# Graph message passing, 17-tap convolution, GRU update and layer norm per batch

A Trainium2 kernel in raw Bass, and a series of changes to it. Each change is traced through the code, then its result is given.

The kernel walks B batches, each in eight chunks of 128 nodes, with the first and last batch peeled off and the middle ones in a `Fori` loop over pairs. TensorE forms scores, summed messages, convolutions and gates in four PSUM tensors of two banks each (`ps_s`, `ps_n`, `ps_c`, `ps_m`), with the fp32 matmul operands split into `hi` and `lo` parts. ScalarE applies the activations and makes most `hi` parts, VectorE makes the `hi` parts of the weights and score rows, the `lo` parts, the masks, the blend and the normalisation, Pool takes the inverse square roots, and the sync engine loads and stores. The gates and the layer norm of batch b - 1 run inside the chunks of batch b, and those of the last batch run after the loop. The engines are ordered by explicit semaphores that count upward over the whole run, most waits naming a count worked out from the batch and chunk.

## The inputs

The reference program's inputs, by name, type and shape:

~~~text
x: float32 [8, 1024, 128]
adj: float32 [8, 1024, 1024]
L0_gnn_w_se: float32 [3, 128]
L0_gnn_b_se: float32 [3]
L0_gnn_conv1_w: float32 [128, 128, 1]
L0_gnn_bn1_g: float32 [128]
L0_gnn_bn1_b: float32 [128]
L0_gnn_bn1_m: float32 [128]
L0_gnn_bn1_v: float32 [128]
L0_gnn_conv2_w: float32 [128, 128, 17]
L0_gnn_bn2_g: float32 [128]
L0_gnn_bn2_b: float32 [128]
L0_gnn_bn2_m: float32 [128]
L0_gnn_bn2_v: float32 [128]
L0_gnn_w_msg: float32 [128, 128]
L0_gnn_b_msg: float32 [128]
L0_gnn_w_ih: float32 [384, 256]
L0_gnn_b_ih: float32 [384]
L0_gnn_w_hh: float32 [384, 128]
L0_gnn_b_hh: float32 [384]
~~~

## The kernel

This version passes the check below.

~~~python
from contextlib import ExitStack
import concourse.bass as bass
from concourse import mybir
F32 = mybir.dt.float32
F32R = mybir.dt.float32r
ALU = mybir.AluOpType
ACT = mybir.ActivationFunctionType
AX = mybir.AxisListType
P = 128
TAPS = 17
PAD = TAPS // 2
EPS = 1e-5
KROWS = 16
ROFF = 32
SOFF = 4
BANK = 512
W_C1 = 0
W_MSG = W_C1 + P
W_SE = W_MSG + P
W_HH = W_SE + SOFF
W_IHC = W_HH + 3 * P
W_IHN = W_IHC + 3 * P
W_C2 = W_IHN + 3 * P
W_ALL = W_C2 + TAPS * P
(G1, B1, M1, V1, G2, B2, M2, V2, BI_R, BI_Z, BI_N, BH_R, BH_Z, BH_N) = range(14)
(SC1, SH1, SC2, SH2, HB_R, HB_Z, HB_N) = range(7)
def build(nc, xT, adjT, w_c1, w_msg, w_se, w_hh, w_ih, w_c2, vec, b_msg, b_se, out):
    B, D, N = xT.shape
    NC = N // P
    HALVES = N // BANK
    PAIR = 2
    SLOTS = NC // PAIR
    CPB = 4
    with ExitStack() as ctx:
        def sb(name, shape, dt=F32):
            return ctx.enter_context(nc.sbuf_tensor(name, shape, dt))
        def pb(name, shape):
            return ctx.enter_context(nc.psum_tensor(name, shape, F32))
        def sem(name):
            return ctx.enter_context(nc.semaphore(name))
        w_hi = sb("w_hi", [P, W_ALL], F32R)
        w_lo = sb("w_lo", [P, W_ALL], F32R)
        vecs = sb("vecs", [P, 14])
        dv = sb("dv", [P, 7])
        bmsg = sb("bmsg", [P, NC, P])
        bse = sb("bse", [P, NC, SOFF])
        ident = sb("ident", [P, P])
        bn_var = sb("bn_var", [P, 2])
        neg_half = sb("neg_half", [P, NC])
        adj_ring = sb("adj_ring", [P, SLOTS, PAIR, N])
        x_f = [sb(f"x_f{p}", [P, N]) for p in range(2)]
        x_hi = [sb(f"x_hi{p}", [P, N], F32R) for p in range(2)]
        x_lo = [sb(f"x_lo{p}", [P, N], F32R) for p in range(2)]
        x_gate = sb("x_gate", [P, N])
        h_f = sb("h_f", [P, N])
        h_hi = [sb(f"h_hi{p}", [P, N + 2 * PAD], F32R) for p in range(2)]
        h_lo = [sb(f"h_lo{p}", [P, N + 2 * PAD], F32R) for p in range(2)]
        msg_f = sb("msg_f", [P, N])
        msg_hi = [sb(f"msg_hi{p}", [P, N], F32R) for p in range(2)]
        msg_lo = [sb(f"msg_lo{p}", [P, N], F32R) for p in range(2)]
        a_f = [sb(f"a_f{k}", [P, N]) for k in range(2)]
        a_hi = [sb(f"a_hi{p}", [P, N], F32R) for p in range(2)]
        a_lo = [sb(f"a_lo{p}", [P, N], F32R) for p in range(2)]
        c_tmp = sb("c_tmp", [P, BANK])
        c_f = sb("c_f", [P, BANK])
        c_hi = sb("c_hi", [P, N], F32R)
        c_lo = sb("c_lo", [P, N], F32R)
        n_hi = sb("n_hi", [P, N], F32R)
        n_lo = sb("n_lo", [P, N], F32R)
        score_l = sb("score_l", [KROWS, N], F32R)
        score_r = sb("score_r", [KROWS, N], F32R)
        s_f = sb("s_f", [P, NC, SOFF])
        s_sq = sb("s_sq", [P, NC, SOFF])
        s_norm = sb("s_norm", [P, NC, 1])
        s_aug = sb("s_aug", [P, NC, P])
        gates = sb("gates", [P, max(3 * N, W_ALL)])
        w_f = gates[:, 0:W_ALL]
        g_r = gates[:, 0:N]
        g_z = gates[:, N:2 * N]
        g_n = gates[:, 2 * N:3 * N]
        stats = sb("stats", [P, NC, 6])
        norm_d = sb("norm_d", [P, NC])
        norm_m = sb("norm_m", [P, NC])
        norm_q = sb("norm_q", [P, NC])
        rstd = sb("rstd", [P, NC])
        y_out = sb("y_out", [P, NC, P])
        ps_s = pb("ps_s", [P, N])
        ps_n = pb("ps_n", [P, N])
        ps_c = pb("ps_c", [P, N])
        ps_m = pb("ps_m", [P, N])
        w_first_in = sem("w_first_in"); w_rest_in = sem("w_rest_in"); v_in = sem("v_in"); x_in = sem("x_in"); xg_in = sem("xg_in")
        adj_in = [sem(f"adj_in{q}") for q in range(SLOTS)]
        y_out_free = sem("y_out_free")
        ident_zero = sem("ident_zero"); ident_set = sem("ident_set")
        w_hi_set = sem("w_hi_set"); w_lo_set = sem("w_lo_set"); se_zero = sem("se_zero")
        consts_set = sem("consts_set"); bn_eps = sem("bn_eps"); bn_rstd = sem("bn_rstd")
        dv_step = sem("dv_step"); dv_set = sem("dv_set"); pads_set = sem("pads_set")
        scores_ready = sem("scores_ready"); nmp_done = sem("nmp_done"); conv2_ready = sem("conv2_ready")
        r_ready = sem("r_ready"); z_ready = sem("z_ready"); hn_ready = sem("hn_ready")
        in_ready = sem("in_ready"); conv1_ready = sem("conv1_ready"); msg_ready = sem("msg_ready")
        s_ready = sem("s_ready"); aug_ready = sem("aug_ready"); yT_ready = sem("yT_ready")
        exp_done = sem("exp_done"); a_hi_set = sem("a_hi_set"); x_hi_set = sem("x_hi_set")
        h_f_set = sem("h_f_set"); h_hi_set = sem("h_hi_set"); msg_hi_set = sem("msg_hi_set")
        c_f_set = sem("c_f_set"); c_hi_set = sem("c_hi_set"); n_hi_set = sem("n_hi_set")
        l_set = sem("l_set"); r_act = sem("r_act"); z_act = sem("z_act"); hn_act = sem("hn_act")
        n_act = sem("n_act")
        masked = sem("masked"); a_lo_set = sem("a_lo_set"); x_lo_set = sem("x_lo_set")
        h_lo_set = sem("h_lo_set"); msg_f_set = sem("msg_f_set"); msg_lo_set = sem("msg_lo_set")
        c_tmp_set = sem("c_tmp_set"); c_lo_set = sem("c_lo_set"); n_lo_set = sem("n_lo_set")
        s_f_set = sem("s_f_set"); s_step = sem("s_step"); aug_set = sem("aug_set")
        r_set = sem("r_set"); rn_set = sem("rn_set"); pre_n_set = sem("pre_n_set")
        y_step = sem("y_step"); y_set = sem("y_set"); stats_set = sem("stats_set")
        norm_step = sem("norm_step"); var_set = sem("var_set"); out_set = sem("out_set")
        rstd_set = sem("rstd_set")
        block = ctx.enter_context(nc.Block())
        def runs(eng, batch):
            batch(0, 0, True, False)
            with eng.Fori(0, (B - 2) // 2) as i:
                batch(i * 2 + 1, 1, False, False)
                batch(i * 2 + 2, 0, False, False)
            batch(B - 1, (B - 1) % 2, False, True)
        @block.sync
        def _(sp):
            def load_x(b, p):
                sp.dma_start(x_f[p][:], xT[b]).then_inc(x_in, 16)
            def load_adj(b, q):
                src = adjT[b, q * PAIR * P:(q + 1) * PAIR * P, :].rearrange("(j p) n -> p j n", p=P)
                sp.dma_start(adj_ring[:, q], src).then_inc(adj_in[q], 16)
            load_x(0, 0)
            sp.dma_start(w_f[:, W_C1:W_C1 + P], w_c1).then_inc(w_first_in, 16)
            sp.dma_start(w_f[:, W_MSG:W_MSG + P], w_msg).then_inc(w_first_in, 16)
            sp.dma_start(w_f[:, W_SE:W_SE + 3], w_se).then_inc(w_first_in, 16)
            sp.dma_start(vecs[:], vec).then_inc(v_in, 16)
            for c in range(NC):
                sp.dma_start(bmsg[:, c, :], b_msg.partition_broadcast(P)).then_inc(v_in, 16)
                sp.dma_start(bse[:, c, 0:3], b_se.partition_broadcast(P)).then_inc(v_in, 16)
            sp.dma_start(w_f[:, W_C2:W_ALL], w_c2).then_inc(w_rest_in, 16)
            load_adj(0, 0)
            sp.dma_start(w_f[:, W_HH:W_HH + 3 * P], w_hh).then_inc(w_rest_in, 16)
            sp.dma_start(w_f[:, W_IHC:W_IHC + 3 * P], w_ih[0:P, :]).then_inc(w_rest_in, 16)
            sp.dma_start(w_f[:, W_IHN:W_IHN + 3 * P], w_ih[P:2 * P, :]).then_inc(w_rest_in, 16)
            for q in range(1, SLOTS):
                load_adj(0, q)
            def load_x_gate(g):
                sp.dma_start(x_gate[:], xT[g]).then_inc(xg_in, 16)
            def store(g):
                sp.wait_ge(out_set, g + 1)
                sp.dma_start(out[g].rearrange("(c p) d -> p c d", p=P), y_out[:]).then_inc(y_out_free, 16)
            def batch(b, p, first, last):
                if not last:
                    if first:
                        sp.wait_ge(x_lo_set, 1)
                    else:
                        sp.wait_ge(c_tmp_set, b * HALVES)
                    load_x(b + 1, 1 - p)
                if not first:
                    load_x_gate(b - 1)
                if not last:
                    for q in range(SLOTS):
                        sp.wait_ge(masked, b * NC + PAIR * (q + 1))
                        load_adj(b + 1, q)
                if not first:
                    store(b - 1)
            runs(sp, batch)
            load_x_gate(B - 1)
            store(B - 1)
            sp.wait_ge(y_out_free, 16 * (B + 1))
        @block.tensor
        def _(pe):
            def three(outs, w0, w1, rhs_hi, rhs_lo, first, last):
                w_h, w_l = w_hi[:, w0:w1], w_lo[:, w0:w1]
                for lhs, rhs, k in ((w_h, rhs_hi, 0), (w_h, rhs_lo, 1), (w_l, rhs_hi, 2)):
                    for o, r in zip(outs, rhs):
                        mm = pe.matmul(o, lhs, r, start=(first and k == 0), stop=(last and k == 2))
                return mm
            def banks(t, off=0):
                return [t[:, off + h * BANK:off + (h + 1) * BANK] for h in range(HALVES)]
            def scores(b, c):
                if c == 0:
                    pe.wait_ge(l_set, b + 1)
                    pe.wait_ge(r_set, b + 1)
                else:
                    pe.wait_ge(masked, b * NC + c)
                for o, r in zip(banks(ps_s), banks(score_r)):
                    mm = pe.matmul(o, score_l[:, c * P:(c + 1) * P], r, start=True, stop=True)
                mm.then_inc(scores_ready, 1)
            def sum_messages(b, p, c, first):
                if c == 0:
                    pe.wait_ge(msg_lo_set, b + 1)
                    if not first:
                        pe.wait_ge(n_lo_set, b)
                pe.wait_ge(a_lo_set, b * NC + c + 1)
                m_h, m_l = (t[p][:, c * P:(c + 1) * P] for t in (msg_hi, msg_lo))
                a_h, a_l = banks(a_hi[c % 2]), banks(a_lo[c % 2])
                for lhs, rhs, k in ((m_h, a_h, 0), (m_h, a_l, 1), (m_l, a_h, 2)):
                    for o, r in zip(banks(ps_n), rhs):
                        mm = pe.matmul(o, lhs, r, start=(c == 0 and k == 0), stop=(c == NC - 1 and k == 2))
                mm.then_inc(nmp_done, 1)
            conv_passes = [(k, s) for k in range(TAPS) for s in range(3)]
            parts = NC // HALVES
            per_part = -(-len(conv_passes) // parts)
            def conv2(b, p, c, first):
                half, part = divmod(c, parts)
                if c == 0:
                    pe.wait_ge(h_lo_set, b + 1)
                if part == 0 and not first:
                    pe.wait_ge(c_tmp_set, (b - 1) * HALVES + half + 1)
                for n in range(part * per_part, min((part + 1) * per_part, len(conv_passes))):
                    k, s = conv_passes[n]
                    w = (w_lo if s == 2 else w_hi)[:, W_C2 + k * P:W_C2 + (k + 1) * P]
                    h = (h_lo if s == 1 else h_hi)[p][:, half * BANK + k:half * BANK + k + BANK]
                    mm = pe.matmul(ps_c[:, half * BANK:(half + 1) * BANK], w, h,
                                   start=(n == 0), stop=(n == len(conv_passes) - 1))
                if part == parts - 1:
                    mm.then_inc(conv2_ready, 1)
            def conv1(n, p):
                pe.wait_ge(x_lo_set, n + 1)
                three(banks(ps_m), W_C1, W_C1 + P, banks(x_hi[p]), banks(x_lo[p]),
                      True, True).then_inc(conv1_ready, 1)
            def by_node(n, p, ps, w0, width):
                for c in range(NC):
                    o = ps[:, c * width:(c + 1) * width]
                    for k, (x, w) in enumerate(((x_hi, w_hi), (x_hi, w_lo), (x_lo, w_hi))):
                        mm = pe.matmul(o, x[p][:, c * P:(c + 1) * P], w[:, w0:w0 + width],
                                       start=(k == 0), stop=(k == 2))
                return mm
            def score_operands(n):
                pe.wait_ge(aug_set, n + 1)
                for c in range(NC):
                    mm = pe.transpose(ps_s[:, c * P:(c + 1) * P], s_aug[:, c, :], ident[:])
                mm.then_inc(aug_ready, 1)
            def gate_hn(g, p):
                three(banks(ps_m), W_HH + 2 * P, W_HH + 3 * P, banks(x_hi[p]), banks(x_lo[p]),
                      True, True).then_inc(hn_ready, 1)
            def gate_rz(g, p, j, ready):
                three(banks(ps_m), W_HH + j * P, W_HH + (j + 1) * P, banks(x_hi[p]), banks(x_lo[p]),
                      True, False)
                three(banks(ps_m), W_IHC + j * P, W_IHC + (j + 1) * P, banks(c_hi), banks(c_lo),
                      False, False)
                three(banks(ps_m), W_IHN + j * P, W_IHN + (j + 1) * P, banks(n_hi), banks(n_lo),
                      False, True).then_inc(ready, 1)
            def gate_r(g, p):
                pe.wait_ge(hn_act, g + 1)
                pe.wait_ge(c_lo_set, (g + 1) * HALVES)
                pe.wait_ge(n_lo_set, g + 1)
                gate_rz(g, p, 0, r_ready)
            def gate_z(g, p):
                pe.wait_ge(r_act, g + 1)
                gate_rz(g, p, 1, z_ready)
            def gate_in(g):
                pe.wait_ge(z_act, g + 1)
                three(banks(ps_m), W_IHC + 2 * P, W_IHC + 3 * P, banks(c_hi), banks(c_lo), True, False)
                three(banks(ps_m), W_IHN + 2 * P, W_IHN + 3 * P, banks(n_hi), banks(n_lo),
                      False, True).then_inc(in_ready, 1)
            def turn_y(g):
                pe.wait_ge(y_set, g + 1)
                for c in range(NC):
                    mm = pe.transpose(ps_m[:, c * P:(c + 1) * P], g_r[:, c * P:(c + 1) * P], ident[:])
                mm.then_inc(yT_ready, 1)
            def batch(b, p, first, last):
                for c in range(NC):
                    if c == NC - 1 and not last:
                        pe.wait_ge(s_f_set, b + 2)
                    scores(b, c)
                    if c == 0 and not first:
                        sum_messages(b - 1, 1 - p, NC - 1, False)
                    if not first:
                        if c == 1:
                            gate_hn(b - 1, 1 - p)
                        if c == 2:
                            gate_r(b - 1, 1 - p)
                        if c == 3:
                            gate_z(b - 1, 1 - p)
                        if c == 4:
                            gate_in(b - 1)
                    if c == 5 and not last:
                        if not first:
                            pe.wait_ge(pre_n_set, b)
                        conv1(b + 1, 1 - p)
                    if c == 6 and not last:
                        pe.wait_ge(h_hi_set, b + 2)
                        by_node(b + 1, 1 - p, ps_m, W_MSG, P).then_inc(msg_ready, 1)
                    if c == 7:
                        if not last:
                            pe.wait_ge(msg_f_set, b + 2)
                        if not first:
                            turn_y(b - 1)
                    conv2(b, p, c, first)
                    if c > 0:
                        sum_messages(b, p, c - 1, first)
                    if c == 6 and not last:
                        pe.wait_ge(masked, b * NC + c + 1)
                        by_node(b + 1, 1 - p, ps_s, W_SE, SOFF).then_inc(s_ready, 1)
                    if c == 7 and not last:
                        pe.wait_ge(masked, (b + 1) * NC)
                        score_operands(b + 1)
            pe.wait_ge(ident_set, 1)
            pe.wait_ge(w_lo_set, 1)
            conv1(0, 0)
            pe.wait_ge(h_hi_set, 1)
            by_node(0, 0, ps_m, W_MSG, P).then_inc(msg_ready, 1)
            by_node(0, 0, ps_s, W_SE, SOFF).then_inc(s_ready, 1)
            score_operands(0)
            pe.wait_ge(w_lo_set, 2)
            pe.wait_ge(pads_set, 4)
            pe.wait_ge(msg_f_set, 1)
            runs(pe, batch)
            p = (B - 1) % 2
            sum_messages(B - 1, p, NC - 1, False)
            pe.wait_ge(out_set, B - 1)
            gate_hn(B - 1, p)
            gate_r(B - 1, p)
            gate_z(B - 1, p)
            gate_in(B - 1)
            turn_y(B - 1)
        @block.scalar
        def _(act):
            def exps(b, c):
                act.wait_ge(scores_ready, b * NC + c + 1)
                act.activation(ps_s[:], ps_s[:], ACT.Exp, scale=-1.0).then_inc(exp_done, 1)
            def a_high(b, c, first):
                if not (first and c < 2):
                    act.wait_ge(nmp_done, b * NC + c - 1)
                act.wait_ge(masked, b * NC + c + 1)
                act.copy(a_hi[c % 2][:], a_f[c % 2][:]).then_inc(a_hi_set, 1)
            def x_high(n, p, reused):
                act.wait_ge(x_in, 16 * (n + 1))
                if reused:
                    act.wait_ge(z_ready, n - 1)
                act.copy(x_hi[p][:], x_f[p][:]).then_inc(x_hi_set, 1)
            def h_high(n, p, reused, prev):
                act.wait_ge(conv1_ready, n + 1)
                if prev:
                    act.wait_ge(h_lo_set, n)
                act.activation(h_f[:], ps_m[:], ACT.Relu, bias=dv[:, SH1:SH1 + 1],
                               scale=dv[:, SC1:SC1 + 1]).then_inc(h_f_set, 1)
                if reused:
                    act.wait_ge(conv2_ready, (n - 1) * HALVES)
                act.activation(h_hi[p][:, PAD:PAD + N], ps_m[:], ACT.Relu, bias=dv[:, SH1:SH1 + 1],
                               scale=dv[:, SC1:SC1 + 1]).then_inc(h_hi_set, 1)
            def msg_high(n, p, reused):
                act.wait_ge(msg_f_set, n + 1)
                if reused:
                    act.wait_ge(nmp_done, (n - 1) * NC)
                act.activation(msg_hi[p][:], msg_f[:], ACT.Relu).then_inc(msg_hi_set, 1)
            def left_operand(n):
                act.wait_ge(aug_ready, n + 1)
                act.copy(score_l[:], ps_s[0:KROWS, :]).then_inc(l_set, 1)
            def c_high(n, half, prev):
                act.wait_ge(c_tmp_set, n * HALVES + half + 1)
                if prev or half:
                    act.wait_ge(c_lo_set, n * HALVES + half)
                act.activation(c_f[:], c_tmp[:], ACT.Relu, bias=dv[:, SH2:SH2 + 1]).then_inc(c_f_set, 1)
                if prev:
                    act.wait_ge(in_ready, n)
                act.activation(c_hi[:, half * BANK:(half + 1) * BANK], c_tmp[:], ACT.Relu,
                               bias=dv[:, SH2:SH2 + 1]).then_inc(c_hi_set, 1)
            def n_high(n, prev):
                act.wait_ge(nmp_done, (n + 1) * NC)
                if prev:
                    act.wait_ge(in_ready, n)
                act.copy(n_hi[:], ps_n[:]).then_inc(n_hi_set, 1)
            def act_hn(g):
                act.wait_ge(hn_ready, g + 1)
                act.activation(g_n, ps_m[:], ACT.Identity, bias=dv[:, HB_N:HB_N + 1],
                               scale=0.5).then_inc(hn_act, 1)
            def act_r(g):
                act.wait_ge(r_ready, g + 1)
                act.activation(g_r, ps_m[:], ACT.Tanh, bias=dv[:, HB_R:HB_R + 1],
                               scale=0.5).then_inc(r_act, 1)
            def act_z(g):
                act.wait_ge(z_ready, g + 1)
                act.activation(g_z, ps_m[:], ACT.Tanh, bias=dv[:, HB_Z:HB_Z + 1],
                               scale=0.5).then_inc(z_act, 1)
            def act_n(g):
                act.wait_ge(pre_n_set, g + 1)
                act.activation(g_r, g_r, ACT.Tanh, bias=vecs[:, BI_N:BI_N + 1]).then_inc(n_act, 1)
            def batch(b, p, first, last):
                for c in range(NC):
                    exps(b, c)
                    a_high(b, c, first)
                    if not first:
                        if c == 0:
                            c_high(b - 1, 1, True)
                            n_high(b - 1, True)
                        if c == 1:
                            act_hn(b - 1)
                        if c == 2:
                            act_r(b - 1)
                        if c == 3:
                            act_z(b - 1)
                    if c == 4 and not last:
                        x_high(b + 1, 1 - p, not first)
                    if c == 4 and not first:
                        act_n(b - 1)
                    if c == 5 and not last:
                        h_high(b + 1, 1 - p, not first, True)
                    if c == 6:
                        if not last:
                            msg_high(b + 1, 1 - p, not first)
                        c_high(b, 0, not first)
                    if c == 7 and not last:
                        left_operand(b + 1)
            x_high(0, 0, False)
            act.wait_ge(dv_set, 1)
            h_high(0, 0, False, False)
            msg_high(0, 0, False)
            left_operand(0)
            runs(act, batch)
            c_high(B - 1, 1, True)
            n_high(B - 1, True)
            act_hn(B - 1)
            act_r(B - 1)
            act_z(B - 1)
            act_n(B - 1)
        @block.vector
        def _(dve):
            def mask(b, c, first):
                if not (first and c < 2):
                    dve.wait_ge(a_lo_set, b * NC + c - 1)
                dve.wait_ge(exp_done, b * NC + c + 1)
                if c % PAIR == 0:
                    dve.wait_ge(adj_in[c // PAIR], 16 * (b + 1))
                dve.tensor_tensor(a_f[c % 2][:], ps_s[:], adj_ring[:, c // PAIR, c % PAIR, :],
                                  ALU.mult).then_inc(masked, 1)
            def a_low(b, c):
                dve.wait_ge(a_hi_set, b * NC + c + 1)
                dve.tensor_tensor(a_lo[c % 2][:], a_f[c % 2][:], a_hi[c % 2][:].bitcast(F32),
                                  ALU.subtract).then_inc(a_lo_set, 1)
            def x_low(n, p):
                dve.wait_ge(x_hi_set, n + 1)
                dve.tensor_tensor(x_lo[p][:], x_f[p][:], x_hi[p][:].bitcast(F32),
                                  ALU.subtract).then_inc(x_lo_set, 1)
            def h_low(n, p):
                dve.wait_ge(h_hi_set, n + 1)
                dve.tensor_tensor(h_lo[p][:, PAD:PAD + N], h_f[:], h_hi[p][:, PAD:PAD + N].bitcast(F32),
                                  ALU.subtract).then_inc(h_lo_set, 1)
            def msg_full(n, prev):
                if prev:
                    dve.wait_ge(msg_lo_set, n)
                dve.wait_ge(msg_ready, n + 1)
                dve.tensor_tensor(msg_f[:], ps_m[:], bmsg[:].rearrange("p c d -> p (c d)"),
                                  ALU.add).then_inc(msg_f_set, 1)
            def msg_low(n, p):
                dve.wait_ge(msg_hi_set, n + 1)
                dve.scalar_tensor_tensor(out=msg_lo[p][:], in0=msg_f[:], scalar=0.0,
                                         in1=msg_hi[p][:].bitcast(F32), op0=ALU.max,
                                         op1=ALU.subtract).then_inc(msg_lo_set, 1)
            STEPS = 10
            def score_rows(n, prev):
                def rows(a, z, right=False):
                    o = ROFF if right else 0
                    return s_aug[:, :, o + a:o + z]
                def done(ins, k):
                    ins.then_inc(s_step, 1)
                    return n * STEPS + k
                if prev:
                    dve.wait_ge(aug_set, n)
                dve.wait_ge(s_ready, n + 1)
                dve.tensor_tensor(s_f[:], ps_s[:, 0:NC * SOFF].rearrange("p (c k) -> p c k", c=NC),
                                  bse[:], ALU.add).then_inc(s_f_set, 1)
                dve.wait_ge(s_f_set, n + 1)
                done(dve.tensor_tensor(s_sq[:], s_f[:], s_f[:], ALU.mult), 1)
                at_hi = done(dve.tensor_copy(rows(0, 3).bitcast(F32R), s_f[:, :, 0:3]), 2)
                dve.wait_ge(s_step, at_hi)
                at_norm = done(dve.tensor_reduce(s_norm[:], s_sq[:, :, 0:3], AX.X, ALU.add), 3)
                at_lo = done(dve.tensor_tensor(rows(3, 6).bitcast(F32R), s_f[:, :, 0:3], rows(0, 3),
                                               ALU.subtract), 4)
                dve.wait_ge(s_step, at_norm)
                at_qhi = done(dve.tensor_copy(rows(12, 13).bitcast(F32R), s_norm[:]), 5)
                dve.wait_ge(s_step, at_lo)
                done(dve.tensor_copy(rows(6, 12), rows(0, 6)), 6)
                dve.wait_ge(s_step, at_qhi)
                at_qlo = done(dve.tensor_tensor(rows(13, 14).bitcast(F32R), s_norm[:], rows(12, 13),
                                                ALU.subtract), 7)
                done(dve.tensor_scalar(rows(0, 6, True), rows(0, 6), -2.0, None, ALU.mult), 8)
                done(dve.tensor_scalar(rows(6, 9, True), rows(3, 6), -2.0, None, ALU.mult), 9)
                done(dve.tensor_scalar(rows(9, 12, True), rows(0, 3), -2.0, None, ALU.mult), 10)
                dve.wait_ge(s_step, at_qlo)
                dve.tensor_copy(rows(14, 16, True), rows(12, 14)).then_inc(aug_set, 1)
            def right_operand(n):
                dve.wait_ge(aug_ready, n + 1)
                dve.tensor_copy(score_r[:], ps_s[ROFF:ROFF + KROWS, :]).then_inc(r_set, 1)
            def c_temp(n, p, half):
                dve.wait_ge(conv2_ready, n * HALVES + half + 1)
                cols = slice(half * BANK, (half + 1) * BANK)
                dve.scalar_tensor_tensor(out=c_tmp[:], in0=ps_c[:, cols], scalar=dv[:, SC2:SC2 + 1],
                                         in1=x_f[p][:, cols], op0=ALU.mult,
                                         op1=ALU.add).then_inc(c_tmp_set, 1)
            def c_low(n, half):
                dve.wait_ge(c_hi_set, n * HALVES + half + 1)
                cols = slice(half * BANK, (half + 1) * BANK)
                dve.tensor_tensor(c_lo[:, cols], c_f[:], c_hi[:, cols].bitcast(F32),
                                  ALU.subtract).then_inc(c_lo_set, 1)
            def n_low(n):
                dve.wait_ge(n_hi_set, n + 1)
                dve.tensor_tensor(n_lo[:], ps_n[:], n_hi[:].bitcast(F32), ALU.subtract).then_inc(n_lo_set, 1)
            def reset_n(g):
                dve.wait_ge(r_act, g + 1)
                dve.scalar_tensor_tensor(out=g_n, in0=g_r, scalar=1.0, in1=g_n, op0=ALU.add,
                                         op1=ALU.mult).then_inc(rn_set, 1)
            def pre_n(g):
                dve.wait_ge(in_ready, g + 1)
                dve.wait_ge(rn_set, g + 1)
                dve.tensor_tensor(g_r, ps_m[:], g_n, ALU.add).then_inc(pre_n_set, 1)
            def blend(g):
                dve.wait_ge(n_act, g + 1)
                dve.wait_ge(xg_in, 16 * (g + 1))
                dve.tensor_tensor(g_n, x_gate[:], g_r, ALU.subtract).then_inc(y_step, 1)
                dve.wait_ge(y_step, 3 * g + 1)
                dve.scalar_tensor_tensor(out=g_z, in0=g_z, scalar=1.0, in1=g_n, op0=ALU.add,
                                         op1=ALU.mult).then_inc(y_step, 1)
                dve.wait_ge(y_step, 3 * g + 2)
                dve.scalar_tensor_tensor(out=g_r, in0=g_z, scalar=0.5, in1=g_r, op0=ALU.mult,
                                         op1=ALU.add).then_inc(y_step, 1)
            def add_x(g):
                dve.wait_ge(y_step, 3 * g + 3)
                dve.tensor_tensor(g_r, g_r, x_gate[:], ALU.add).then_inc(y_set, 1)
            NORM_STEPS = 6
            def norm_stats(g):
                dve.wait_ge(yT_ready, g + 1)
                for c in range(NC):
                    ins = dve.bn_stats(stats[:, c, :], ps_m[:, c * P:(c + 1) * P])
                ins.then_inc(stats_set, 1)
                me, qe, mo, qo = (stats[:, :, k] for k in (1, 2, 4, 5))
                half = P // 2
                dve.wait_ge(stats_set, g + 1)
                dve.tensor_tensor(norm_d[:], me, mo, ALU.subtract).then_inc(norm_step, 1)
                dve.tensor_tensor(norm_m[:], me, mo, ALU.add).then_inc(norm_step, 1)
                dve.tensor_tensor(norm_q[:], qe, qo, ALU.add).then_inc(norm_step, 1)
                dve.wait_ge(norm_step, NORM_STEPS * g + 2)
                dve.tensor_tensor(norm_d[:], norm_d[:], norm_d[:], ALU.mult).then_inc(norm_step, 1)
                dve.tensor_scalar(norm_m[:], norm_m[:], 0.5, None, ALU.mult).then_inc(norm_step, 1)
                dve.wait_ge(norm_step, NORM_STEPS * g + 4)
                dve.scalar_tensor_tensor(out=norm_q[:], in0=norm_d[:], scalar=half / 2, in1=norm_q[:],
                                         op0=ALU.mult, op1=ALU.add).then_inc(norm_step, 1)
                dve.wait_ge(norm_step, NORM_STEPS * g + 6)
                dve.tensor_scalar(rstd[:], norm_q[:], 1.0 / P, EPS, ALU.mult, ALU.add).then_inc(var_set, 1)
            def norm_apply(g):
                dve.wait_ge(rstd_set, g + 1)
                dve.wait_ge(y_out_free, 16 * (g + 1))
                for c in range(NC):
                    ins = dve.tensor_scalar(y_out[:, c, :], ps_m[:, c * P:(c + 1) * P],
                                            norm_m[:, c:c + 1], rstd[:, c:c + 1], ALU.subtract, ALU.mult)
                ins.then_inc(out_set, 1)
            def batch(b, p, first, last):
                for c in range(NC):
                    mask(b, c, first)
                    if c == 0 and not first:
                        c_temp(b - 1, 1 - p, 1)
                    a_low(b, c)
                    if not first:
                        if c == 0:
                            c_low(b - 1, 1)
                            n_low(b - 1)
                        if c == 2:
                            reset_n(b - 1)
                    if c == 4 and not last:
                        x_low(b + 1, 1 - p)
                    if not first:
                        if c == 4:
                            pre_n(b - 1)
                        if c == 5:
                            blend(b - 1)
                            add_x(b - 1)
                    if c == 5 and not last:
                        h_low(b + 1, 1 - p)
                    if c == 6:
                        c_temp(b, p, 0)
                        if not last:
                            msg_full(b + 1, True)
                            msg_low(b + 1, 1 - p)
                        c_low(b, 0)
                        if not last:
                            score_rows(b + 1, True)
                    if c == 7:
                        if not first:
                            norm_stats(b - 1)
                        if not last:
                            right_operand(b + 1)
                        if not first:
                            norm_apply(b - 1)
            for p in range(2):
                for t in (h_hi, h_lo):
                    dve.memset(t[p][:, 0:PAD].bitcast(F32), 0.0)
                    dve.memset(t[p][:, PAD + N:].bitcast(F32), 0.0).then_inc(pads_set, 1)
            dve.memset(s_aug[:], 0.0).then_inc(se_zero, 1)
            dve.wait_ge(se_zero, 1)
            dve.memset(s_aug[:, :, 14:16], 1.0)
            dve.memset(s_aug[:, :, ROFF + 12:ROFF + 14], 1.0)
            dve.memset(bse[:, :, 3:4], 0.0)
            dve.memset(w_f[:, W_SE + 3:W_SE + 4], 0.0).then_inc(se_zero, 1)
            dve.memset(y_out[:, 0, :], 0.0).then_inc(y_out_free, 16)
            x_low(0, 0)
            def split_weights(w0, w1, k):
                dve.tensor_copy(w_hi[:, w0:w1], w_f[:, w0:w1]).then_inc(w_hi_set, 1)
                dve.wait_ge(w_hi_set, k)
                dve.tensor_tensor(w_lo[:, w0:w1], w_f[:, w0:w1], w_hi[:, w0:w1].bitcast(F32),
                                  ALU.subtract).then_inc(w_lo_set, 1)
            dve.wait_ge(se_zero, 2)
            dve.wait_ge(w_first_in, 16 * 3)
            split_weights(W_C1, W_SE + SOFF, 1)
            dve.wait_ge(v_in, 16 * (1 + 2 * NC))
            dve.tensor_scalar(bn_var[:], vecs[:, V1:V2 + 1:V2 - V1], EPS, None, ALU.add).then_inc(bn_eps, 1)
            dve.wait_ge(bn_rstd, 1)
            for k, (g, b, m, sc, sh) in enumerate(((G1, B1, M1, SC1, SH1), (G2, B2, M2, SC2, SH2))):
                dve.tensor_tensor(dv[:, sc:sc + 1], vecs[:, g:g + 1], bn_var[:, k:k + 1],
                                  ALU.mult).then_inc(dv_step, 1)
                dve.wait_ge(dv_step, 2 * k + 1)
                dve.tensor_tensor(bn_var[:, k:k + 1], vecs[:, m:m + 1], dv[:, sc:sc + 1],
                                  ALU.mult).then_inc(dv_step, 1)
                dve.wait_ge(dv_step, 2 * k + 2)
                dve.tensor_tensor(dv[:, sh:sh + 1], vecs[:, b:b + 1], bn_var[:, k:k + 1], ALU.subtract)
            dve.tensor_tensor(dv[:, HB_R:HB_Z + 1], vecs[:, BI_R:BI_Z + 1], vecs[:, BH_R:BH_Z + 1],
                              ALU.add).then_inc(dv_step, 1)
            dve.wait_ge(dv_step, 5)
            dve.tensor_scalar(dv[:, HB_R:HB_Z + 1], dv[:, HB_R:HB_Z + 1], 0.5, None, ALU.mult)
            dve.tensor_scalar(dv[:, HB_N:HB_N + 1], vecs[:, BH_N:BH_N + 1], 0.5, None,
                              ALU.mult).then_inc(dv_set, 1)
            h_low(0, 0)
            msg_full(0, False)
            msg_low(0, 0)
            score_rows(0, False)
            right_operand(0)
            dve.wait_ge(w_rest_in, 16 * 4)
            split_weights(W_HH, W_ALL, 2)
            runs(dve, batch)
            c_temp(B - 1, (B - 1) % 2, 1)
            c_low(B - 1, 1)
            n_low(B - 1)
            reset_n(B - 1)
            pre_n(B - 1)
            blend(B - 1)
            add_x(B - 1)
            norm_stats(B - 1)
            norm_apply(B - 1)
        @block.gpsimd
        def _(pool):
            pool.memset(neg_half[:], -0.5).then_inc(consts_set, 1)
            pool.memset(ident[:], 0.0).then_inc(ident_zero, 1)
            pool.wait_ge(ident_zero, 1)
            pool.affine_select(out=ident[:], in_=ident[:], compare_op=ALU.not_equal, fill=1.0, base=0,
                               pattern=[[-1, P]], channel_multiplier=1).then_inc(ident_set, 1)
            pool.wait_ge(consts_set, 1)
            pool.wait_ge(bn_eps, 1)
            pool.tensor_tensor(bn_var[:], bn_var[:], neg_half[:, 0:2], ALU.pow).then_inc(bn_rstd, 1)
            def norm_scale(g):
                pool.wait_ge(var_set, g + 1)
                pool.tensor_tensor(rstd[:], rstd[:], neg_half[:], ALU.pow).then_inc(rstd_set, 1)
            with pool.Fori(0, B) as g:
                norm_scale(g)
_ORDER = ["xT", "adjT", "w_c1", "w_msg", "w_se", "w_hh", "w_ih", "w_c2", "vec", "b_msg", "b_se"]
def kernel(**inputs):
    import numpy as np
    import concourse.bacc as bacc
    from concourse.bass_utils import run_bass_kernel_spmd
    a = {k.replace("L0_gnn_", ""): np.asarray(v) for k, v in inputs.items()}
    d = a["x"].shape[-1]
    arrays = {
        "xT": a["x"].transpose(0, 2, 1),
        "adjT": a["adj"].transpose(0, 2, 1),
        "w_c1": a["conv1_w"][:, :, 0].T,
        "w_msg": a["w_msg"].T,
        "w_se": a["w_se"].T,
        "w_hh": a["w_hh"].T,
        "w_ih": a["w_ih"].T,
        "w_c2": a["conv2_w"].transpose(1, 2, 0).reshape(d, -1),
        "vec": np.stack([a["bn1_g"], a["bn1_b"], a["bn1_m"], a["bn1_v"],
                         a["bn2_g"], a["bn2_b"], a["bn2_m"], a["bn2_v"],
                         *a["b_ih"].reshape(3, d), *a["b_hh"].reshape(3, d)], axis=1),
        "b_msg": a["b_msg"],
        "b_se": a["b_se"],
    }
    arrays = {k: np.ascontiguousarray(v) for k, v in arrays.items()}
    nc = bacc.Bacc("TRN2", target_bir_lowering=False, num_devices=1)
    args = [nc.dram_tensor(f"{n}_in", arrays[n].shape, F32, kind="ExternalInput").ap() for n in _ORDER]
    out = nc.dram_tensor("out", a["x"].shape, F32, kind="ExternalOutput").ap()
    build(nc, *args, out)
    r = run_bass_kernel_spmd(nc, [{f"{n}_in": arrays[n] for n in _ORDER}], core_ids=[0])
    return r.results[0]["out"]
~~~

## The check

Each version is built for the chip and then run in the instruction-level simulator with its race detector on. The run must end, and the outputs must be finite and agree with the reference within bounds. A version can fail by a data race (a PSUM bank conflict among them), a semaphore race, a deadlock, NaN or inf, wrong values, a read of memory that it has not written, or a refusal by the build. The simulator fills memory that was never written with NaN and refuses most reads of bytes that still belong to an earlier tile.

## Change 1, to the kernel above

~~~diff
--- before.py
+++ after.py
@@ -307,7 +307,6 @@
             runs(pe, batch)
             p = (B - 1) % 2
             sum_messages(B - 1, p, NC - 1, False)
-            pe.wait_ge(out_set, B - 1)
             gate_hn(B - 1, p)
             gate_r(B - 1, p)
             gate_z(B - 1, p)
~~~

The change removes the tensor engine's wait on `out_set` that stood before the last `gate_hn`, after the batch loop. Two things are to be checked: whether `norm_apply(B - 2)` has finished reading `ps_m` before `gate_hn(B - 1)` writes it, and whether `act_r(B - 1)` writes `g_r` only after `turn_y(B - 2)` has read it.

In batch B - 1 at `c == 7` VectorE issues `mask`, `a_low(b, c)`, then `norm_stats(b - 1)` and `norm_apply(b - 1)`. The last two serve batch B - 2 and read all 1024 columns of `ps_m`, filled by `turn_y(B - 2)`. TensorE goes on to `conv2` in `ps_c` and `sum_messages` in `ps_n`. Its last wait on VectorE is `pe.wait_ge(a_lo_set, b * NC + c + 1)` for chunk 7, a count of 8B, raised by the `a_low` that stands before `norm_stats`.

`gate_hn` has no wait of its own. Its first matmul writes columns 0 to 511 of `ps_m`. With two banks per PSUM tensor this is bank 6, which `bn_stats` reads for chunks 0 to 3. Nothing orders the two. The Trainium skill's PSUM page forbids two engines in one bank and quadrant at once, and the matmul also replaces values still to be normalised.

`act_r(B - 1)` waits for `r_ready` at B, from `gate_r(B - 1)`, queued behind `turn_y(B - 2)`. Matmuls complete in program order, so `g_r` is safe.

Verdict: it fails with a data race.

Result: the version failed with a data race.

~~~text
PsumBankConflict: PSUM bank conflict (core 0): PE WRITE(ps_m) and the earlier DVE READ(ps_m) both use PSUM bank 6, partitions 0-31, and nothing orders them: the earlier instruction is DVE instruction #513 and engine PE is only synchronized with DVE instructions through #509. Two engines may not access one 2048-byte PSUM bank within the same 32-partition quadrant at the same time, reads included and whether or not their bytes overlap (here partitions 0-127 on DVE and 0-127 on PE): the bank is one single-ported RAM per partition and the hardware does not arbitrate. On trn2 the NEFF runs to completion and NRT reports TRAINIUM_NC_ERROR_TYPE_PSUM_COLLISION (NRT_EXEC_COMPLETED_WITH_ERR, code 1004), a colliding read can return corrupted data and a colliding Activation or DVE write is mostly dropped; measured for every pairing of a PE write, an Activation read or write and a DVE read or write in one block, clean across quadrants and across banks. Order the two with a semaphore wait, or put them on different banks. (neuron-cc's scheduler fences such pairs, in a pass concourse does not run; Tile serializes the accesses to each PSUM bank.)
[cut]
~~~

## Change 2, to the kernel above

~~~diff
--- before.py
+++ after.py
@@ -90,7 +90,7 @@
         ps_m = pb("ps_m", [P, N])
         w_first_in = sem("w_first_in"); w_rest_in = sem("w_rest_in"); v_in = sem("v_in"); x_in = sem("x_in"); xg_in = sem("xg_in")
         adj_in = [sem(f"adj_in{q}") for q in range(SLOTS)]
-        y_out_free = sem("y_out_free")
+        out_done = sem("out_done")
         ident_zero = sem("ident_zero"); ident_set = sem("ident_set")
         w_hi_set = sem("w_hi_set"); w_lo_set = sem("w_lo_set"); se_zero = sem("se_zero")
         consts_set = sem("consts_set"); bn_eps = sem("bn_eps"); bn_rstd = sem("bn_rstd")
@@ -142,10 +142,11 @@
             for q in range(1, SLOTS):
                 load_adj(0, q)
             def load_x_gate(g):
+                sp.wait_ge(y_set, g)
                 sp.dma_start(x_gate[:], xT[g]).then_inc(xg_in, 16)
             def store(g):
                 sp.wait_ge(out_set, g + 1)
-                sp.dma_start(out[g].rearrange("(c p) d -> p c d", p=P), y_out[:]).then_inc(y_out_free, 16)
+                sp.dma_start(out[g].rearrange("(c p) d -> p c d", p=P), y_out[:]).then_inc(out_done, 16)
             def batch(b, p, first, last):
                 if not last:
                     if first:
@@ -164,7 +165,7 @@
             runs(sp, batch)
             load_x_gate(B - 1)
             store(B - 1)
-            sp.wait_ge(y_out_free, 16 * (B + 1))
+            sp.wait_ge(out_done, 16 * B)
         @block.tensor
         def _(pe):
             def three(outs, w0, w1, rhs_hi, rhs_lo, first, last):
@@ -229,7 +230,9 @@
                 for c in range(NC):
                     mm = pe.transpose(ps_s[:, c * P:(c + 1) * P], s_aug[:, c, :], ident[:])
                 mm.then_inc(aug_ready, 1)
-            def gate_hn(g, p):
+            def gate_hn(g, p, any_before):
+                if any_before:
+                    pe.wait_ge(out_set, g)
                 three(banks(ps_m), W_HH + 2 * P, W_HH + 3 * P, banks(x_hi[p]), banks(x_lo[p]),
                       True, True).then_inc(hn_ready, 1)
             def gate_rz(g, p, j, ready):
@@ -266,7 +269,7 @@
                         sum_messages(b - 1, 1 - p, NC - 1, False)
                     if not first:
                         if c == 1:
-                            gate_hn(b - 1, 1 - p)
+                            gate_hn(b - 1, 1 - p, True)
                         if c == 2:
                             gate_r(b - 1, 1 - p)
                         if c == 3:
@@ -307,8 +310,7 @@
             runs(pe, batch)
             p = (B - 1) % 2
             sum_messages(B - 1, p, NC - 1, False)
-            pe.wait_ge(out_set, B - 1)
-            gate_hn(B - 1, p)
+            gate_hn(B - 1, p, True)
             gate_r(B - 1, p)
             gate_z(B - 1, p)
             gate_in(B - 1)
@@ -362,10 +364,12 @@
                 act.copy(n_hi[:], ps_n[:]).then_inc(n_hi_set, 1)
             def act_hn(g):
                 act.wait_ge(hn_ready, g + 1)
+                act.wait_ge(y_set, g)
                 act.activation(g_n, ps_m[:], ACT.Identity, bias=dv[:, HB_N:HB_N + 1],
                                scale=0.5).then_inc(hn_act, 1)
             def act_r(g):
                 act.wait_ge(r_ready, g + 1)
+                act.wait_ge(yT_ready, g)
                 act.activation(g_r, ps_m[:], ACT.Tanh, bias=dv[:, HB_R:HB_R + 1],
                                scale=0.5).then_inc(r_act, 1)
             def act_z(g):
@@ -538,7 +542,7 @@
                 dve.tensor_scalar(rstd[:], norm_q[:], 1.0 / P, EPS, ALU.mult, ALU.add).then_inc(var_set, 1)
             def norm_apply(g):
                 dve.wait_ge(rstd_set, g + 1)
-                dve.wait_ge(y_out_free, 16 * (g + 1))
+                dve.wait_ge(out_done, 16 * g)
                 for c in range(NC):
                     ins = dve.tensor_scalar(y_out[:, c, :], ps_m[:, c * P:(c + 1) * P],
                                             norm_m[:, c:c + 1], rstd[:, c:c + 1], ALU.subtract, ALU.mult)
@@ -590,7 +594,6 @@
             dve.memset(s_aug[:, :, ROFF + 12:ROFF + 14], 1.0)
             dve.memset(bse[:, :, 3:4], 0.0)
             dve.memset(w_f[:, W_SE + 3:W_SE + 4], 0.0).then_inc(se_zero, 1)
-            dve.memset(y_out[:, 0, :], 0.0).then_inc(y_out_free, 16)
             x_low(0, 0)
             def split_weights(w0, w1, k):
                 dve.tensor_copy(w_hi[:, w0:w1], w_f[:, w0:w1]).then_inc(w_hi_set, 1)
~~~

The change replaces `y_out_free` and its memset with `out_done`, counted by stores alone, and adds waits on `y_set`, `out_set` and `yT_ready` in `load_x_gate`, `gate_hn`, `act_hn` and `act_r`. Two things are to be checked: whether `norm_apply`'s wait for `16 * g` covers the previous store's read of `y_out`, and whether each added wait's count is reached without depending on the waiting instruction.

Each `store` adds 16 to `out_done`, and no other line does. `store(g)` waits for `out_set` at `g + 1`, raised by the last `tensor_scalar` of `norm_apply(g)`. When `norm_apply(g)` waits, only stores 0 to g - 1 can have counted, so 16g is reached once each has its full 16. At g = 0 nothing has read `y_out`, and the closing wait `16 * B` matches B stores.

On the sync queue `load_x_gate(g)` follows `store(g - 1)`, whose wait on `out_set` at g implies `norm_stats(g - 1)`, hence `turn_y(g - 1)`, hence `y_set` at g. `gate_hn(g)` asks for `norm_apply(g - 1)`, fed by `turn_y(g - 1)`, which TensorE issues earlier, at `c == 7` of batch g. `act_hn(g)` asks for `add_x(g - 1)`, which needs `act_n(g - 1)`; ScalarE issues that at `c == 4` of batch g, before `act_hn(g)`. `act_r(g)` asks for `turn_y(g - 1)`, ahead of the `gate_r(g)` it already awaits. No count depends on its waiter.

Verdict: it passes the check.

Result: the version passed the check.

## Change 3, on top of change 2

~~~diff
--- before.py
+++ after.py
@@ -58,7 +58,7 @@
         msg_f = sb("msg_f", [P, N])
         msg_hi = [sb(f"msg_hi{p}", [P, N], F32R) for p in range(2)]
         msg_lo = [sb(f"msg_lo{p}", [P, N], F32R) for p in range(2)]
-        a_f = [sb(f"a_f{k}", [P, N]) for k in range(2)]
+        a_f = sb("a_f", [P, N])
         a_hi = [sb(f"a_hi{p}", [P, N], F32R) for p in range(2)]
         a_lo = [sb(f"a_lo{p}", [P, N], F32R) for p in range(2)]
         c_tmp = sb("c_tmp", [P, BANK])
@@ -324,7 +324,7 @@
                 if not (first and c < 2):
                     act.wait_ge(nmp_done, b * NC + c - 1)
                 act.wait_ge(masked, b * NC + c + 1)
-                act.copy(a_hi[c % 2][:], a_f[c % 2][:]).then_inc(a_hi_set, 1)
+                act.copy(a_hi[c % 2][:], a_f[:]).then_inc(a_hi_set, 1)
             def x_high(n, p, reused):
                 act.wait_ge(x_in, 16 * (n + 1))
                 if reused:
@@ -419,17 +419,15 @@
             act_n(B - 1)
         @block.vector
         def _(dve):
-            def mask(b, c, first):
-                if not (first and c < 2):
-                    dve.wait_ge(a_lo_set, b * NC + c - 1)
+            def mask(b, c):
                 dve.wait_ge(exp_done, b * NC + c + 1)
                 if c % PAIR == 0:
                     dve.wait_ge(adj_in[c // PAIR], 16 * (b + 1))
-                dve.tensor_tensor(a_f[c % 2][:], ps_s[:], adj_ring[:, c // PAIR, c % PAIR, :],
+                dve.tensor_tensor(a_f[:], ps_s[:], adj_ring[:, c // PAIR, c % PAIR, :],
                                   ALU.mult).then_inc(masked, 1)
             def a_low(b, c):
                 dve.wait_ge(a_hi_set, b * NC + c + 1)
-                dve.tensor_tensor(a_lo[c % 2][:], a_f[c % 2][:], a_hi[c % 2][:].bitcast(F32),
+                dve.tensor_tensor(a_lo[c % 2][:], a_f[:], a_hi[c % 2][:].bitcast(F32),
                                   ALU.subtract).then_inc(a_lo_set, 1)
             def x_low(n, p):
                 dve.wait_ge(x_hi_set, n + 1)
@@ -439,9 +437,7 @@
                 dve.wait_ge(h_hi_set, n + 1)
                 dve.tensor_tensor(h_lo[p][:, PAD:PAD + N], h_f[:], h_hi[p][:, PAD:PAD + N].bitcast(F32),
                                   ALU.subtract).then_inc(h_lo_set, 1)
-            def msg_full(n, prev):
-                if prev:
-                    dve.wait_ge(msg_lo_set, n)
+            def msg_full(n):
                 dve.wait_ge(msg_ready, n + 1)
                 dve.tensor_tensor(msg_f[:], ps_m[:], bmsg[:].rearrange("p c d -> p (c d)"),
                                   ALU.add).then_inc(msg_f_set, 1)
@@ -451,15 +447,13 @@
                                          in1=msg_hi[p][:].bitcast(F32), op0=ALU.max,
                                          op1=ALU.subtract).then_inc(msg_lo_set, 1)
             STEPS = 10
-            def score_rows(n, prev):
+            def score_rows(n):
                 def rows(a, z, right=False):
                     o = ROFF if right else 0
                     return s_aug[:, :, o + a:o + z]
                 def done(ins, k):
                     ins.then_inc(s_step, 1)
                     return n * STEPS + k
-                if prev:
-                    dve.wait_ge(aug_set, n)
                 dve.wait_ge(s_ready, n + 1)
                 dve.tensor_tensor(s_f[:], ps_s[:, 0:NC * SOFF].rearrange("p (c k) -> p c k", c=NC),
                                   bse[:], ALU.add).then_inc(s_f_set, 1)
@@ -549,7 +543,7 @@
                 ins.then_inc(out_set, 1)
             def batch(b, p, first, last):
                 for c in range(NC):
-                    mask(b, c, first)
+                    mask(b, c)
                     if c == 0 and not first:
                         c_temp(b - 1, 1 - p, 1)
                     a_low(b, c)
@@ -572,11 +566,11 @@
                     if c == 6:
                         c_temp(b, p, 0)
                         if not last:
-                            msg_full(b + 1, True)
+                            msg_full(b + 1)
                             msg_low(b + 1, 1 - p)
                         c_low(b, 0)
                         if not last:
-                            score_rows(b + 1, True)
+                            score_rows(b + 1)
                     if c == 7:
                         if not first:
                             norm_stats(b - 1)
@@ -621,9 +615,9 @@
             dve.tensor_scalar(dv[:, HB_N:HB_N + 1], vecs[:, BH_N:BH_N + 1], 0.5, None,
                               ALU.mult).then_inc(dv_set, 1)
             h_low(0, 0)
-            msg_full(0, False)
+            msg_full(0)
             msg_low(0, 0)
-            score_rows(0, False)
+            score_rows(0)
             right_operand(0)
             dve.wait_ge(w_rest_in, 16 * 4)
             split_weights(W_HH, W_ALL, 2)
~~~

The change makes `a_f` one buffer throughout and removes the vector engine's waits on `a_lo_set`, `msg_lo_set` and `aug_set` from `mask`, `msg_full` and `score_rows`. Two things are to be checked: whether `mask` overwrites `a_f` only after `a_high` and `a_low` have read the previous chunk, and whether `msg_full` and `score_rows` rewrite `msg_f`, `s_f` and `s_aug` only after their earlier uses end.

`a_low(0, 0)` reads `a_f` and raises `a_lo_set` to 1. The next VectorE instruction is the `tensor_tensor` of `mask(0, 1)`, which overwrites the same buffer. It waits only for `exp_done` at 2, since `adj_in` is tested on even chunks. `exps(0, 1)` follows `scores(0, 1)`, which waits for `masked` at 1, from `mask(0, 0)`. TensorE's first wait on `a_lo_set`, for `sum_messages` of chunk 0, stands after `scores(0, 1)`.

The read in `a_high(0, 0)` is covered, because `a_low(0, 0)` waited for `a_hi_set` at 1. The read in `a_low(0, 0)` has only issue order behind it. The Trainium skill's VectorE page calls the flush between ops a start-to-start gap, not a fence. The harm it measures is a read after a write; this is a write after a read, and the check counts it as a race.

`msg_full(n)` waits for `msg_ready` at n + 1, from a TensorE already past `msg_lo_set` at n. `score_rows(n)` waits for `s_ready` at n + 1, behind `aug_set` at n and the transposes of `score_operands(n - 1)`. Those two hold.

Verdict: it fails with a data race.

Result: the version failed with a data race.

~~~text
RaceCondition: Single-core race (core 0)
WRITE(a_f) without proper synchronization with prior op READ(a_f) which is DVE instruction #46, but this WRITE is only synchronized with DVE instructions through #45.
Prior Instruction I-2040 : DVE TensorTensor wait:S[a_hi_set]>=1 out=[dt.float32r@a_lo0_set:[[1024, 128], [1, 1024]]] in=[dt.float32@a_f_set:[[1024, 128], [1, 1024]], dt.float32@a_hi0_set:[[1024, 128], [1, 1024]]] op=AluOpType.subtract  update:S[a_lo_set]++1
Current Instruction I-2042 : DVE TensorTensor wait:S[exp_done]>=2 out=[dt.float32@a_f_set:[[1024, 128], [1, 1024]]] in=[dt.float32@ps_s_set:[[1024, 128], [1, 1024]], dt.float32@adj_ring_set+1024:[[8192, 128], [1, 1024]]] op=AluOpType.mult  update:S[masked]++1
~~~
